# Deeper buffering of gathered expert input rows and expert output rows, with both sets of buffers re-placed over memory whose earlier use is over

A Trainium2 kernel in raw Bass, reviewed for correctness before it was run.

## The reference

~~~python
import numpy as np
import jax
import jax.numpy as jnp
def _softmax(x, axis=-1):
    return jax.nn.softmax(x, axis=axis)
def _gelu(x):
    return jax.nn.gelu(x, approximate=True)
def _silu(x):
    return jax.nn.silu(x)
def _sigmoid(x):
    return jax.nn.sigmoid(x)
def _layernorm(x, axis=-1, eps=1e-05):
    m = jnp.mean(x, axis=axis, keepdims=True)
    v = jnp.var(x, axis=axis, keepdims=True)
    return (x - m) / jnp.sqrt(v + eps)
def _scatter_add(tgt, idx, src, axis=0):
    return tgt.at[idx].add(src)
def _segment_sum(src, seg, n):
    return jax.ops.segment_sum(src, seg, n)
kernel_name = 'mk_prb_d1_jaxref_r8_1775c2'
def setup_inputs(seed: int=0):
    np.random.seed(seed)
    _w = jnp.asarray
    def _L0_attn_setup():
        import jax, jax.numpy as jnp
        import numpy as np
        NUM_HEADS = 8
        NORM_EPS = 1e-05
        def _gla_scan(q, k, v, g):
            B, T, H, Dk = q.shape
            Dv = v.shape[-1]
            qs, ks, vs, gs = [jnp.swapaxes(x, 0, 1) for x in (q, k, v, g)]
            def step(S, inp):
                qt, kt, vt, gt = inp
                S = jnp.exp(gt)[..., None] * S + kt[..., None] * vt[..., None, :]
                ot = jnp.einsum('bhk,bhkv->bhv', qt, S)
                return (S, ot)
            S0 = jnp.zeros((B, H, Dk, Dv), jnp.float32)
            _, o = jax.lax.scan(step, S0, (qs, ks, vs, gs))
            return jnp.swapaxes(o, 0, 1)
        key = jax.random.key(seed)
        ks = jax.random.split(key, 5)
        B, T, D = (4, 256, 128)
        s = 0.02
        return {'hidden_states': jax.random.normal(ks[0], (B, T, D), jnp.float32), 'Wq': jax.random.normal(ks[1], (D, D), jnp.float32) * s, 'Wf': jax.random.normal(ks[2], (D, D), jnp.float32) * s, 'Wi': jax.random.normal(ks[3], (D, D), jnp.float32) * s, 'g_weight': jnp.ones((D,), jnp.float32), 'Wo': jax.random.normal(ks[4], (D, D), jnp.float32) * s}
    _L0_attn_in = _L0_attn_setup()
    def _L0_ffn_setup():
        import jax, jax.numpy as jnp
        import numpy as np
        import math
        MAX_NORM = 0.95
        CURVATURE = 1.0
        TOP_K = 2
        EPS = 1e-07
        def _project_to_ball(x):
            norm = jnp.clip(jnp.linalg.norm(x, axis=-1, keepdims=True), EPS, None)
            scale = jnp.where(norm > MAX_NORM, MAX_NORM / norm, jnp.ones_like(norm))
            return x * scale
        key = jax.random.key(seed)
        ks = jax.random.split(key, 8)
        B, N, D, E, F = (2, 256, 128, 8, 512)
        x = jax.random.normal(ks[0], (B, N, D), dtype=jnp.float32)
        c = jax.random.normal(ks[1], (E, D), dtype=jnp.float32)
        centroids = c / jnp.linalg.norm(c, axis=-1, keepdims=True) * 0.5
        Wp = jax.random.normal(ks[2], (D, D), dtype=jnp.float32) * 0.02
        bp = jnp.zeros((D,), dtype=jnp.float32)
        W1 = jax.random.normal(ks[3], (E, D, F), dtype=jnp.float32) * 0.02
        b1 = jnp.zeros((E, F), dtype=jnp.float32)
        W2 = jax.random.normal(ks[4], (E, F, D), dtype=jnp.float32) * 0.02
        b2 = jnp.zeros((E, D), dtype=jnp.float32)
        return {'x': x, 'centroids': centroids, 'Wp': Wp, 'bp': bp, 'W1': W1, 'b1': b1, 'W2': W2, 'b2': b2}
    _L0_ffn_in = _L0_ffn_setup()
    _d = {'L0_attn_hidden_states': _L0_attn_in['hidden_states'], 'L0_attn_Wq': _L0_attn_in['Wq'], 'L0_attn_Wf': _L0_attn_in['Wf'], 'L0_attn_Wi': _L0_attn_in['Wi'], 'L0_attn_g_weight': _L0_attn_in['g_weight'], 'L0_attn_Wo': _L0_attn_in['Wo'], 'L0_ffn_centroids': _L0_ffn_in['centroids'], 'L0_ffn_Wp': _L0_ffn_in['Wp'], 'L0_ffn_bp': _L0_ffn_in['bp'], 'L0_ffn_W1': _L0_ffn_in['W1'], 'L0_ffn_b1': _L0_ffn_in['b1'], 'L0_ffn_W2': _L0_ffn_in['W2'], 'L0_ffn_b2': _L0_ffn_in['b2']}
    _x0 = _d['L0_attn_hidden_states']
    _d['L0_attn_hidden_states'] = jax.random.normal(jax.random.fold_in(jax.random.key(seed), 1), (8, 256, 128), dtype=_x0.dtype)
    del _x0
    return _d
def reference(L0_attn_hidden_states, L0_attn_Wq, L0_attn_Wf, L0_attn_Wi, L0_attn_g_weight, L0_attn_Wo, L0_ffn_centroids, L0_ffn_Wp, L0_ffn_bp, L0_ffn_W1, L0_ffn_b1, L0_ffn_W2, L0_ffn_b2):
    def _L0_attn_ref(hidden_states, Wq, Wf, Wi, g_weight, Wo):
        import jax, jax.numpy as jnp
        import numpy as np
        NUM_HEADS = 8
        NORM_EPS = 1e-05
        def _gla_scan(q, k, v, g):
            B, T, H, Dk = q.shape
            Dv = v.shape[-1]
            qs, ks, vs, gs = [jnp.swapaxes(x, 0, 1) for x in (q, k, v, g)]
            def step(S, inp):
                qt, kt, vt, gt = inp
                S = jnp.exp(gt)[..., None] * S + kt[..., None] * vt[..., None, :]
                ot = jnp.einsum('bhk,bhkv->bhv', qt, S)
                return (S, ot)
            S0 = jnp.zeros((B, H, Dk, Dv), jnp.float32)
            _, o = jax.lax.scan(step, S0, (qs, ks, vs, gs))
            return jnp.swapaxes(o, 0, 1)
        B, T, D = hidden_states.shape
        H = NUM_HEADS
        q = hidden_states @ Wq
        f = (hidden_states @ Wf).astype(jnp.float32)
        i = hidden_states @ Wi
        q = q * jax.nn.sigmoid(q)
        k = 1.0 - jax.nn.sigmoid(f)
        g = jax.nn.log_sigmoid(f)
        split = lambda x: x.reshape(B, T, H, -1)
        q, k, v, g = (split(q), split(k), split(i), split(g))
        scale = q.shape[-1] ** (-0.5)
        o = _gla_scan(q * scale, k, v, g)
        o = o.reshape(B, T, D)
        o = o * jax.lax.rsqrt(jnp.mean(o * o, axis=-1, keepdims=True) + NORM_EPS)
        o = o * g_weight
        return o @ Wo
    def _L0_ffn_ref(x, centroids, Wp, bp, W1, b1, W2, b2):
        import jax, jax.numpy as jnp
        import numpy as np
        import math
        MAX_NORM = 0.95
        CURVATURE = 1.0
        TOP_K = 2
        EPS = 1e-07
        def _project_to_ball(x):
            norm = jnp.clip(jnp.linalg.norm(x, axis=-1, keepdims=True), EPS, None)
            scale = jnp.where(norm > MAX_NORM, MAX_NORM / norm, jnp.ones_like(norm))
            return x * scale
        B, N, D = x.shape
        E = centroids.shape[0]
        x_hyper = _project_to_ball(x @ Wp + bp)
        c_proj = _project_to_ball(centroids)
        x_norm_sq = jnp.sum(x_hyper * x_hyper, axis=-1)
        c_norm_sq = jnp.sum(c_proj * c_proj, axis=-1)
        x_norm_sq = jnp.clip(x_norm_sq, None, 0.99)
        c_norm_sq = jnp.clip(c_norm_sq, None, 0.99)
        dot = jnp.einsum('bnd,ed->bne', x_hyper, c_proj)
        diff_sq = jnp.maximum(x_norm_sq[..., None] + c_norm_sq - 2.0 * dot, 0.0)
        denom = (1.0 - x_norm_sq)[..., None] * (1.0 - c_norm_sq) + EPS
        arg = jnp.clip(1.0 + 2.0 * diff_sq / denom, 1.0 + EPS, None)
        dist = jnp.arccosh(arg)
        routing_logits = -dist / math.sqrt(CURVATURE)
        top_v, top_i = jax.lax.top_k(routing_logits, TOP_K)
        top_w = jax.nn.softmax(top_v, axis=-1)
        comb = jnp.sum(jax.nn.one_hot(top_i, E, dtype=x.dtype) * top_w[..., None], axis=2)
        h = jax.nn.gelu(jnp.einsum('bnd,edf->bnef', x, W1) + b1, approximate=False)
        y = jnp.einsum('bnef,efd->bned', h, W2) + b2
        out = jnp.einsum('bne,bned->bnd', comb, y)
        return out
    x = L0_attn_hidden_states
    xn = _layernorm(x, axis=-1)
    x = x + _L0_attn_ref(xn, L0_attn_Wq, L0_attn_Wf, L0_attn_Wi, L0_attn_g_weight, L0_attn_Wo) + _L0_ffn_ref(xn, L0_ffn_centroids, L0_ffn_Wp, L0_ffn_bp, L0_ffn_W1, L0_ffn_b1, L0_ffn_W2, L0_ffn_b2)
    return x
_drawn_inputs = setup_inputs
def setup_inputs(seed=0):
    import zlib
    import numpy as np
    out = dict(_drawn_inputs(seed))
    spreads = {'L0_attn_g_weight': (1.0, 0.2),
     'L0_ffn_bp': (0.0, 0.1),
     'L0_ffn_b1': (0.0, 0.459),
     'L0_ffn_b2': (0.0, 0.1)}
    factors = {}
    for name, (base, spread) in spreads.items():
        noise = np.random.default_rng([zlib.crc32(name.encode()), seed]).standard_normal(out[name].shape)
        drawn = base * np.exp(spread * noise) if base else spread * noise
        out[name] = jnp.asarray(drawn.astype(out[name].dtype))
    for name, factor in factors.items():
        out[name] = (out[name] * factor).astype(out[name].dtype)
    return out
~~~

## The kernel before

This version passed the check below.

Parts that the change does not touch are left out, as marked.

~~~python
from contextlib import ExitStack
import numpy as np
import concourse.bass as bass
from concourse import mybir
F32 = mybir.dt.float32
F32R = mybir.dt.float32r
BF16 = mybir.dt.bfloat16
I32 = mybir.dt.int32
U32 = mybir.dt.uint32
ALU = mybir.AluOpType
ACT = mybir.ActivationFunctionType
AX = mybir.AxisListType
P = 128
def gla_and_routed_experts(
    nc: bass.Bass,
    x_in: bass.AP,
    wq_in: bass.AP,
    wf_in: bass.AP,
    wi_in: bass.AP,
    gw_in: bass.AP,
    wo_in: bass.AP,
    cent_in: bass.AP,
    wp_in: bass.AP,
    bp_in: bass.AP,
    w1_in: bass.AP,
    b1_in: bass.AP,
    w2_in: bass.AP,
    b2_in: bass.AP,
    out: bass.AP,
):
    BATCH, T, D = x_in.shape
    H = 8
    DK = D // H
    E, _, F = w1_in.shape
    N = BATCH * T
    NB = N // P
    GB = 2
    G = BATCH // GB
    GT = GB * T
    BPG = GT // P
    TOPK = 2
    PAIRS = TOPK * NB
    TILES = (N * TOPK + E * (P - 1)) // P
    FC = F // P
    BANK = 512
    TP = T + 2
    QUAD = 4
    QUADS = DK // QUAD
    STEPS = G * DK
    LN_EPS = RMS_EPS = 1e-5
    MAX_NORM, BALL_EPS, NORM_CAP = 0.95, 1e-7, 0.99
    ARG_MIN = float(np.float32(1.0) + np.float32(BALL_EPS))
    FAR = 1e30
    RSQRT_GUESS = float(0x5F3759DF)
    NEWTON = 3
    WARM = 8
    QSCALE = float(DK) ** -0.5
    ROWS_OUT = TOPK * N
    SH = P.bit_length() - 1
    assert D == P and GB == 2 and GT == BANK and F == BANK and TILES == 39 and DK * H == D and N & (N - 1) == 0
    STATES = 4
    PRODUCTS = 2 * QUAD
    SPREADS = 8
    LAG = 6
    XRS = 6
    XTS = 3
    W1S = 8
    HGS = 3
    YBS = 4
    PER_TILE = 2 * FC + 1
    UNITS_OF_STEPS, STEPS_OF_UNITS = 20, 3
    FIRST_STEP = 4
    UNITS = (TILES + 1) * PER_TILE
    SUMS_AT = (7, 9, 11, 13)
    VALUES_AT = (9, 11, 13, 15)
    DIAGONALS_FROM = 20
    DV_ROW = 576
    xn_dram = nc.dram_tensor("normalised_rows", (N, D), F32).ap()
    dv_dram = nc.dram_tensor("value_differences", (G, P, DV_ROW), F32).ap()
    ys_dram = nc.dram_tensor("expert_rows_out", (ROWS_OUT, D), F32).ap()
    with ExitStack() as ctx:
        def sb(name, shape, dt=F32):
            return ctx.enter_context(nc.sbuf_tensor(name, shape, dt))
        def sem(name):
            return ctx.enter_context(nc.semaphore(name))
        banks = ctx.enter_context(nc.psum_tensor("banks", [P, 8, BANK], F32))
        bank = [banks[:, i, :] for i in range(8)]
        differences = banks[:, 2:4, :].rearrange("p b t -> p (b t)")[:, BANK - TP:BANK + TP]
        turned_rows = [bank[i][:, 0:P] for i in range(2)]
        expert_out = [bank[2 + i][:, 0:P] for i in range(2)]
        first_out = [bank[6 + i] for i in range(2)]
        added, projected_out = bank[4], bank[5]
        norm2_ps = projected_out[:, 0:BPG]
        x_sb = sb("x_sb", [P, NB, D])
        acc = x_sb
        xn = sb("xn", [P, NB, D])
        xn_t = sb("xn_t", [P, BATCH, T + 3])
        stats = sb("stats", [P, NB, 6])
        mean_var = sb("mean_var", [P, NB, 2])
        var = sb("var", [P, NB])
        rstd = sb("rstd", [P, NB])
        shift = sb("shift", [P, NB])
        halves = sb("halves", [P, NB])
        wq = sb("wq", [P, D])
        wf = sb("wf", [P, D])
        wi = sb("wi", [P, D])
        wi_q = sb("wi_q", [P, D])
        wi_neg = sb("wi_neg", [P, D])
        wp = sb("wp", [P, D])
        wz = sb("wz", [P, D + E + 1])
        wpc_t = sb("wpc_t", [P, D])
        wo = sb("wo", [P, D])
        gwo = sb("gwo", [P, D])
        gwo_q = wo
        gw = sb("gw", [P, 1])
        w1_of = [sb(f"w1_of{i}", [P, F]) for i in range(W1S)]
        w2 = sb("w2", [P, E, FC * D])
        b1_rows = sb("b1_rows", [E * FC, P])
        b1 = sb("b1", [P, E, FC])
        b2 = sb("b2", [P, E, D])
        warm = sb("warm", [P, 1])
        ident = sb("ident", [P, P])
        centre = sb("centre", [P, P])
        turn_q = sb("turn_q", [P, P])
        ones = sb("ones", [P, P])
        before = sb("before", [P, P])
        head_of = sb("head_of", [P, H])
        head_ones = sb("head_ones", [P, D])
        gather = sb("gather", [P, QUADS, QUAD * H])
        iota_e = sb("iota_e", [P, E])
        iota_e8 = sb("iota_e8", [P, E])
        tile_row = sb("tile_row", [1, TILES])
        not_first = sb("not_first", [P, E, NB])
        first_slot = sb("first_slot", [P, TILES, PAIRS], BF16)
        pair_no = sb("pair_no", [P, PAIRS], BF16)
        token_no = sb("token_no", [P, 1])
        q_t = sb("q_t", [P, G, GT])
        x_t = q_t
        gate = sb("gate", [P, BATCH, TP])
        v_t = sb("v_t", [P, G, GT])
        dv = [sb(f"dv{i}", [P, GB, TP]) for i in range(SPREADS)]
        state = [sb(f"state{i}", [P, GB, TP]) for i in range(STATES)]
        dv_rows = [state[g][:].rearrange("p b t -> p (b t)") for g in range(G)]
        qstate = sb("qstate", [P, PRODUCTS, GT])
        q_sum = sb("q_sum", [P, G, GT])
        q_v = q_sum
        o_t = sb("o_t", [P, GT])
        o_sq = sb("o_sq", [P, GT])
        att = sb("att", [P, G - 1, GT])
        rms = sb("rms", [P, 3, NB])
        cent = sb("cent", [E + 1, D])
        cp_bp = sb("cp_bp", [P, E + 1])
        cp_prod = sb("cp_prod", [P, 2 * E + 1])
        zz = sb("zz", [P, NB])
        c_sum = sb("c_sum", [P, 2 * E + 1])
        c_s = sb("c_s", [P, 4, E])
        c_n2 = sb("c_n2", [P, E])
        c_om = sb("c_om", [P, E])
        xnorm = sb("xnorm", [P, NB])
        r_tok = [sb(f"r_tok{i}", [P, NB]) for i in range(8)]
        r_big = [sb(f"r_big{i}", [P, NB, E]) for i in range(7)]
        hot = sb("hot", [P, TOPK, NB, E])
        chosen = sb("chosen", [P, NB, E])
        m12 = sb("m12", [P, TOPK, NB])
        u_a = sb("u_a", [P, TOPK, NB])
        u_b = sb("u_b", [P, TOPK, NB])
        u_c = sb("u_c", [P, TOPK, NB])
        weight = sb("weight", [P, TOPK, NB])
        tot = sb("tot", [P, E, NB])
        inc = sb("inc", [P, E, NB])
        exc = sb("exc", [P, E, NB])
        cnt_i = sb("cnt_i", [P, 2, E], I32)
        pad_f = sb("pad_f", [P, 3, E])
        of_slot = sb("of_slot", [P, TOPK, NB, E])
        pos_f = sb("pos_f", [P, PAIRS])
        pos_i = sb("pos_i", [P, 2, PAIRS], I32)
        lane = sb("lane", [P, PAIRS], BF16)
        slot0 = sb("slot0", [P, PAIRS], BF16)
        in_tile = sb("in_tile", [P, TILES, PAIRS], BF16)
        told = sb("told", [P, 2 * TILES, PAIRS], BF16)
        token_of = sb("token_of", [P, TILES])
        place_f = sb("place_f", [P, TILES])
        place = sb("place", [P, TILES], U32)
        source = sb("source", [P, TILES], U32)
        own_f = sb("own_f", [1, TILES, E])
        own_s = sb("own_s", [1, TILES])
        own = sb("own", [1, TILES + 1], I32)
        xs = [sb(f"xs{i}", [P, D]) for i in range(XRS)]
        xs_t = [sb(f"xs_t{i}", [P, P]) for i in range(XTS)]
        rows_used = xn_t[:].rearrange("p b t -> p (b t)")
        hg = [rows_used[:, i * F:(i + 1) * F] for i in range(HGS)]
        yb = [rows_used[:, HGS * F + i * D:HGS * F + (i + 1) * D] for i in range(YBS)]
        y_rows = sb("y_rows", [P, TOPK, NB, D])
        halves_of_y = y_rows[:].rearrange("p k n d -> p (k n d)").bitcast(BF16)
        lane_no = halves_of_y[:, 0:P * PAIRS].rearrange("p (a k) -> p a k", k=PAIRS)
        in_lane = halves_of_y[:, P * PAIRS:2 * P * PAIRS].rearrange("p (a k) -> p a k", k=PAIRS)
        weigh = xn[:].rearrange("p (k n) d -> p k n d", k=TOPK)
        s_x = [sem(f"s_x{g}") for g in range(G)]
        s_cent = sem("s_cent")
        s_wp = sem("s_wp")
        s_w = sem("s_w")
        s_b1in = sem("s_b1in")
        s_b2 = sem("s_b2")
        s_wo = sem("s_wo")
        s_w2 = sem("s_w2")
        s_const = sem("s_const")
        s_dve = sem("s_dve")
        s_xr = sem("s_xr")
        s_xt = sem("s_xt")
        s_wpp = sem("s_wpp")
        s_wpc = sem("s_wpc")
        s_cpe = sem("s_cpe")
        s_cpt = sem("s_cpt")
        s_csum = sem("s_csum")
        s_cn = sem("s_cn")
        s_cvp = sem("s_cvp")
        s_cv = sem("s_cv")
        s_zp = sem("s_zp")
        s_zq = sem("s_zq")
        s_zread = sem("s_zread")
        s_csr = sem("s_csr")
        s_rstd = sem("s_rstd")
        s_xn = sem("s_xn")
        s_xd = sem("s_xd")
        s_xtp = sem("s_xtp")
        s_xnt = sem("s_xnt")
        s_proj = sem("s_proj")
        s_taken = sem("s_taken")
        s_dvs = [sem(f"s_dvs{g}") for g in range(G)]
        s_dv = [sem(f"s_dv{i}") for i in range(SPREADS)]
        s_b1g = sem("s_b1g")
        s_b1 = sem("s_b1")
        s_gwo = sem("s_gwo")
        s_route = sem("s_route")
        s_rank = sem("s_rank")
        s_tile = sem("s_tile")
        s_told_a = sem("s_told_a")
        s_told_d = sem("s_told_d")
        s_lane = sem("s_lane")
        s_inv = sem("s_inv")
        s_place = sem("s_place")
        s_own = sem("s_own")
        s_weight = sem("s_weight")
        s_diag = sem("s_diag")
        s_scan = sem("s_scan")
        s_qs = sem("s_qs")
        s_red = sem("s_red")
        s_qv = sem("s_qv")
        s_ot = sem("s_ot")
        s_osq = sem("s_osq")
        s_norm = sem("s_norm")
        s_att = sem("s_att")
        s_att_sb = sem("s_att_sb")
        s_mean = sem("s_mean")
        s_rms = sem("s_rms")
        s_acc = sem("s_acc")
        s_xs = [sem(f"s_xs{i}") for i in range(XRS)]
        s_b2f = sem("s_b2f")
        s_w1of = [sem(f"s_w1of{i}") for i in range(W1S)]
# ... lines 260 to 265 left out
        s_yb = sem("s_yb")
        s_ys = [sem(f"s_ys{i}") for i in range(YBS)]
        s_yg = [sem(f"s_yg{g}") for g in range(G)]
        s_ysum = sem("s_ysum")
# ... lines 270 to 284 left out
        PROJ = [("d", 0, 2), ("f", 0, 4), ("d", 1, 2), ("f", 1, 5), ("d", 2, 2), ("f", 2, 6), ("d", 3, 2), ("f", 3, 4)]
        PROJ += [("q", g, (5, 6, 4, 5)[g]) for g in range(G)]
        PROJ += [("i", g, (6, 4, 5, 6)[g]) for g in range(G)]
        PROJ += [("s", g, 5) for g in range(G)]
        RC = E + 1
        bp = cp_bp[:, E:E + 1]
        Z_BANK, PER_BANK, Z_BANKS = 2, 3, 6
# ... lines 292 to 299 left out
        def taken(kind, g):
            return 1 + [k for k, (a, b, _) in enumerate(PROJ) if (a, b) == (kind, g)][0]
        def last_in_bank(k):
            earlier = [m for m in range(k) if PROJ[m][2] == PROJ[k][2]]
            return 1 + earlier[-1] if earlier else 0
        def first_of(j):
            return j % QUAD * QUADS * H + j // QUAD * H
        def units_by(n):
            return min(max(n - FIRST_STEP + 1, 0) * UNITS_OF_STEPS // STEPS_OF_UNITS, UNITS)
        def slot_after(n):
            return -(-units_by(n) // PER_TILE)
        def second_layer_step(t):
            return [n for n in range(STEPS) if units_by(n) >= (t + 1) * PER_TILE + 2 * FC][0]
        def expert_registers(engine, name, first, last):
            regs = [engine.alloc_register(f"{name}_{t}") for t in range(first, last)]
            engine.load(regs, own[0:1, first:last])
            return [engine.snap(r, min_val=0, max_val=E - 1) for r in regs]
        EACH_LOAD = 8
        RSQRT_STEPS = 2 + 3 * NEWTON
        EARLY = G - 1
        LAST_GATHER_AT, ADD_AT, OUTPUT_AT, NORMS_AT, MEAN_AT = 1, 2, 3, 6, 8
        FINISH_EACH = 2
        BY_PE, LAST = (0, 1), (3, 2)
        made = {}
        block = ctx.enter_context(nc.Block())
        @block.gpsimd
        def _(pool):
            V = nc.gpsimd
            count = [0]
            def link(ins, name=None):
                count[0] += 1
                ins.then_inc(s_const, 1)
                pool.wait_ge(s_const, count[0])
                if name:
                    made[name] = count[0]
            link(V.memset(ones[:], 1.0), "ones")
            link(V.memset(ident[:], 0.0))
            link(V.affine_select(out=ident[:], in_=ident[:], compare_op=ALU.not_equal, fill=1.0,
                                 base=0, pattern=[[-1, P]], channel_multiplier=1), "ident")
            link(V.tensor_scalar(centre[:], ident[:], 1.0 / D, None, ALU.subtract), "centre")
            link(V.memset(xn_t[:, :, 0:1], 0.0))
            link(V.memset(xn_t[:, :, T + 1:T + 3], 0.0))
            link(V.memset(gate[:, :, 0:1], 0.0))
            link(V.memset(gate[:, :, T + 1:TP], 0.0), "edges")
            link(V.iota(first_slot[:], [[P, TILES], [0, PAIRS]], base=0, channel_multiplier=0, allow_small_or_imprecise_dtypes=True))
            link(V.iota(lane_no, [[1, P], [0, PAIRS]], base=0, channel_multiplier=0, allow_small_or_imprecise_dtypes=True))
            pool.wait_ge(s_w, 48)
            link(V.tensor_copy(in_quads(wi_q[:]), by_quad(wi[:])))
            link(V.tensor_scalar(wi_neg[:], wi_q[:], -1.0, None, ALU.mult), "weights")
            link(V.affine_select(out=before[:], in_=ones[:], compare_op=ALU.is_gt, fill=0.0,
                                 base=0, pattern=[[1, P]], channel_multiplier=-1), "before")
            link(V.iota(iota_e[:], [[1, E]], base=0, channel_multiplier=0, allow_small_or_imprecise_dtypes=True))
            link(V.iota(iota_e8[:], [[1, E]], base=E, channel_multiplier=0, allow_small_or_imprecise_dtypes=True))
            link(V.iota(tile_row[:], [[P, TILES]], base=0, channel_multiplier=0, allow_small_or_imprecise_dtypes=True))
            link(V.memset(not_first[:], 1.0))
            link(V.memset(not_first[:, :, 0], 0.0), "routing")
            link(V.iota(token_no[:], [[0, 1]], base=P, channel_multiplier=-1, allow_small_or_imprecise_dtypes=True))
            link(V.iota(pair_no[:], [[-1, PAIRS]], base=PAIRS - 1, channel_multiplier=0, allow_small_or_imprecise_dtypes=True), "slots")
            link(V.tensor_copy(in_quads(turn_q[:]), by_quad(ident[:])))
            pool.wait_ge(s_wo, 32)
            link(V.tensor_scalar(gwo[:], wo[:], gw[:, 0:1], None, ALU.mult), "gwo")
            link(V.memset(head_of[:], QSCALE))
            link(V.affine_select(out=head_of[:], in_=head_of[:], compare_op=ALU.is_ge,
                                 fill=0.0, base=0, pattern=[[-DK, H]], channel_multiplier=1))
            link(V.affine_select(out=head_of[:], in_=head_of[:], compare_op=ALU.is_ge,
                                 fill=0.0, base=DK - 1, pattern=[[DK, H]], channel_multiplier=-1))
            link(V.tensor_copy(head_ones[:].rearrange("p (r h) -> p r h", h=H),
                               head_of[:].unsqueeze(1).to_broadcast([P, DK, H])), "head_ones")
            link(V.memset(gather[:], 0.0))
            for q in range(QUADS):
                link(V.tensor_copy(gather[:, q, q * H:(q + 1) * H], head_of[:]), "gather")
            def fetch_rows(t):
                if t >= XRS:
                    pool.wait_ge(s_tr, t - XRS + 1)
                V.indirect_dma_start(
                    out=xs[t % XRS][:], out_offset=None, in_=xn_dram,
                    in_offset=bass.IndirectOffsetOnAxis(ap=source[:, t:t + 1], axis=0)).then_inc(s_xs[t % XRS], 16)
            last_row = pool.alloc_register("last_row")
            limit = pool.alloc_register("limit")
            pool.reg_mov(last_row, ROWS_OUT - 1)
            def return_rows(t):
                pool.wait_ge(s_yb, t + 1)
                pool.reg_add(limit, last_row, 0)
                V.indirect_dma_start(
                    out=ys_dram, out_offset=bass.IndirectOffsetOnAxis(ap=place[:, t:t + 1], axis=0),
                    in_=yb[t % YBS], in_offset=None, bounds_check=pool.snap(limit, min_val=0, max_val=ROWS_OUT - 1),
                    oob_is_err=False).then_inc(s_ys[t % YBS], 16)
            def values(g):
                pool.wait_ge(s_taken, taken("s", g))
                V.tensor_tensor(q_v[:, g, :], q_sum[:, g, :], v_t[:, g, :], ALU.mult).then_inc(s_qv, 1)
            pool.wait_ge(s_xd, 16 * G)
            pool.wait_ge(s_place, 1)
            for t in range(XRS):
                fetch_rows(t)
            sent = 0
            for n in range(STEPS):
                if n in VALUES_AT:
                    values(VALUES_AT.index(n))
                while sent < TILES and second_layer_step(sent) < n:
                    if sent + XRS < TILES:
                        fetch_rows(sent + XRS)
                    return_rows(sent)
                    sent += 1
            for t in range(sent, TILES):
                if t + XRS < TILES:
                    fetch_rows(t + XRS)
                return_rows(t)
        @block.sync
        def _(sp):
            for g in range(G):
                sp.dma_start(x_sb[:, tiles_of(g), :], x_rows[:, tiles_of(g), :]).then_inc(s_x[g], 16)
            sp.dma_start(wi[:], wi_in).then_inc(s_w, 16)
            sp.dma_start(wf[:], wf_in).then_inc(s_w, 16)
            sp.dma_start(wq[:], wq_in).then_inc(s_w, 16)
            sp.dma_start(wo[:], wo_in).then_inc(s_wo, 16)
            sp.dma_start(gw[:], gw_in.rearrange("(p o) -> p o", o=1)).then_inc(s_wo, 16)
            sp.dma_start(b1_rows[:], b1_in.rearrange("e (c p) -> (e c) p", p=P)).then_inc(s_b1in, 16)
            sp.wait_ge(s_x[G - 1], 16)
            sp.dma_start(w2[:].rearrange("p e (c d) -> p e c d", c=FC),
                         w2_in.rearrange("e (c p) d -> p e c d", p=P)).then_inc(s_w2, 16)
            def send_rows(g):
                sp.wait_ge(s_xn, g + 1)
                sp.dma_start(xn_rows[:, tiles_of(g), :], xn[:, tiles_of(g), :]).then_inc(s_xd, 16)
            def send_differences(g):
                sp.wait_ge(s_taken, taken("d", g))
                sp.dma_start(dv_dram[g, :, 0:GB * TP], dv_rows[g]).then_inc(s_dvs[g], 16)
            def load_differences(n):
                g, j = n // DK, n % DK
                if n % DK == 0:
                    sp.wait_ge(s_dvs[g], 16)
                if n >= SPREADS:
                    sp.wait_ge(s_scan, n - SPREADS + 1)
                sp.dma_start(dv[n % SPREADS][:].rearrange("p b t -> p (b t)"),
                             bass.AP(tensor=dv_dram.tensor, offset=(g * P + first_of(j)) * DV_ROW,
                                     ap=[[DV_ROW, H], [0, DK], [1, GB * TP]])).then_inc(s_dv[n % SPREADS], 16)
            send_rows(0)
            send_rows(1)
            send_differences(0)
            send_rows(2)
            send_differences(1)
            for n in range(SPREADS):
                load_differences(n)
            send_rows(3)
            sp.dma_start(b2[:], b2_in.unsqueeze(0).to_broadcast([P, E, D])).then_inc(s_b2, 16)
            send_differences(2)
            send_differences(3)
            def load_w1(t, e):
                sp.dma_start(w1_of[t % W1S][:], w1_in[bass.ds(e, 1), :, :].rearrange("o d f -> (o d) f")).then_inc(s_w1of[t % W1S], 16)
            sp.wait_ge(s_own, 1)
            owner = []
            for n in range(SPREADS, STEPS):
                while len(owner) < TILES and len(owner) < slot_after(n - SPREADS - LAG) + W1S:
                    t = len(owner)
                    if t % EACH_LOAD == 0:
                        loaded = expert_registers(sp, "w1_of", t, min(t + EACH_LOAD, TILES))
                    owner.append(loaded[t % EACH_LOAD])
                    if t >= W1S:
                        sp.wait_ge(s_l1, t - W1S + 1)
                    load_w1(t, owner[t])
                load_differences(n)
            for u in range(YBS):
                sp.wait_ge(s_ys[u], 16 * len(range(u, TILES, YBS)))
            ys_rows = ys_dram.rearrange("(k n p) d -> p k n d", k=TOPK, p=P)
            for g in (3, 0, 1, 2):
                for k in range(TOPK):
                    sp.dma_start(y_rows[:, k, tiles_of(g), :], ys_rows[:, k, tiles_of(g), :]).then_inc(s_yg[g], 16)
            for k, g in enumerate(LAST):
                sp.wait_ge(s_last, k + 1)
                sp.dma_start(out_rows[:, tiles_of(g), :], acc[:, tiles_of(g), :]).then_inc(s_out, 16)
            sp.wait_ge(s_out, 16 * (G - len(BY_PE)))
            sp.wait_ge(s_out_a, 16 * len(BY_PE))
        @block.scalar
        def _(act):
            A = nc.scalar
# ... lines 474 to 507 left out
                act.wait_ge(s_xtp, g + 1)
                A.copy(channels(g), bank[g % 2][:].rearrange("p (b t) -> p b t", b=GB)).then_inc(s_xnt, 1)
            def take(kind, g):
                k = taken(kind, g) - 1
                b = PROJ[k][2]
                act.wait_ge(s_proj, k + 1)
                rows = bank[b][:].rearrange("p (b t) -> p b t", b=GB)
                if kind == "d":
                    A.copy(dv_rows[g], differences).then_inc(s_taken, 1)
                elif kind == "i":
                    A.copy(v_t[:, g, :], bank[b][:]).then_inc(s_taken, 1)
                elif kind == "f":
                    A.activation(gate[:, batches_of(g), 1:T + 1], rows, ACT.Sigmoid).then_inc(s_taken, 1)
                elif kind == "q":
                    A.activation(q_t[:, g, :], bank[b][:], ACT.Silu).then_inc(s_taken, 1)
                else:
                    A.copy(q_sum[:, g, :], bank[b][:]).then_inc(s_taken, 1)
            act.wait_ge(s_rstd, 1)
            normalise(0)
            normalise(1)
            act.wait_ge(s_const, made["edges"])
            channel_major(0)
            normalise(2)
            channel_major(1)
            take("d", 0)
            take("f", 0)
            normalise(3)
            channel_major(2)
            take("d", 1)
            take("f", 1)
            channel_major(3)
            take("d", 2)
            take("f", 2)
            take("d", 3)
            take("f", 3)
            take("q", 0)
            take("q", 1)
            act.wait_ge(s_const, made["slots"])
            act.wait_ge(s_tile, 1)
            A.activation(told[:, 0:TILES, :], in_tile[:], ACT.Copy, scale=token_no[:, 0:1]).then_inc(s_told_a, 1)
            act.wait_ge(s_b1g, 1)
            A.copy(b1[:].rearrange("p e c -> p (e c)"), bank[1][:, 0:E * FC]).then_inc(s_b1, 1)
            A.copy(gwo_q[:], bank[1][:, P:P + D]).then_inc(s_gwo, 1)
            take("q", 2)
            take("q", 3)
            for g in range(G):
                take("i", g)
            def turned(t):
                act.wait_ge(s_tr, t + 1)
                if t >= XTS:
                    act.wait_ge(s_l1, t - XTS + 1)
                A.copy(xs_t[t % XTS][:], turned_rows[t % 2]).then_inc(s_xst, 1)
            def gelu(t, e):
                act.wait_ge(s_l1, t + 1)
                if t >= HGS:
                    act.wait_ge(s_l2, t - HGS + 1)
                for c in range(FC):
                    last = A.activation(hg[t % HGS][:, c * P:(c + 1) * P], first_out[t % 2][:, c * P:(c + 1) * P], ACT.Gelu,
                                        bias=b1[:, bass.ds(e, 1), c:c + 1].rearrange("p o c -> p (o c)"))
                last.then_inc(s_hg, 1)
            def bias(t, e):
                if t >= 2:
                    act.wait_ge(s_yb, t - 1)
                A.copy(expert_out[t % 2], b2[:, bass.ds(e, 1), :].rearrange("p o d -> p (o d)")).then_inc(s_b2f, 1)
            def expert_rows(t):
                act.wait_ge(s_l2, t + 1)
                if t >= YBS:
                    act.wait_ge(s_ys[t % YBS], 16 * (t // YBS))
                A.copy(yb[t % YBS], expert_out[t % 2]).then_inc(s_yb, 1)
            def squares(g):
                act.wait_ge(s_ot, g + 1)
                if g > 0:
                    act.wait_ge(s_norm, g)
                A.activation(o_sq[:], o_t[:], ACT.Square).then_inc(s_osq, 1)
            def attended(g):
                act.wait_ge(s_att, g + 1)
                A.copy(att[:, g, :], projected_out[:]).then_inc(s_att_sb, 1)
            def weights_on_diagonals(i):
                for k in range(TOPK):
                    A.activation(weigh[:, k, i, :], ident[:], ACT.Copy, scale=weight[:, k, i:i + 1]).then_inc(s_diag, 1)
            act.wait_ge(s_own, 1)
            act.wait_ge(s_b2, 16)
            owner = []
            def expert_of(t):
                if t == len(owner):
                    owner.extend(expert_registers(act, "b_of", t, min(t + EACH_LOAD, TILES)))
                return owner[t]
            act.wait_ge(s_primed, 1)
            bias(0, expert_of(0))
            bias(1, expert_of(1))
            turned(0)
            turned(1)
            for s in range(TILES + 1):
                for g in range(G):
                    if s == slot_after(SUMS_AT[g]):
                        take("s", g)
                for g in range(EARLY):
                    if s == slot_after((g + 1) * DK + LAST_GATHER_AT):
                        squares(g)
                    if s == slot_after((g + 1) * DK + OUTPUT_AT):
                        attended(g)
                if s == DIAGONALS_FROM:
                    act.wait_ge(s_weight, 1)
                    act.wait_ge(s_xd, 16 * G)
                if 0 <= s - DIAGONALS_FROM < BPG * len(BY_PE):
                    weights_on_diagonals(s - DIAGONALS_FROM)
                if s < TILES:
                    gelu(s, expert_of(s))
                if s > 0:
                    expert_rows(s - 1)
                    if s + 1 < TILES:
                        bias(s + 1, expert_of(s + 1))
                if s + 2 < TILES:
                    turned(s + 2)
            for g in BY_PE:
                act.wait_ge(s_ysum, g + 1)
                A.copy(acc[:, tiles_of(g), :].rearrange("p n d -> p (n d)"), bank[g][:]).then_inc(s_fin, 1)
                act.wait_ge(s_fin, g + 1)
                act.dma_start(out_rows[:, tiles_of(g), :], acc[:, tiles_of(g), :]).then_inc(s_out_a, 16)
        @block.tensor
        def _(pe):
            M = nc.tensor
            pe.wait_ge(s_const, made["ones"])
            for _ in range(WARM):
                M.matmul(bank[6][:, 0:P], ones[:], ones[:], start=True, stop=True)
            pe.wait_ge(s_const, made["ident"])
            def turn_raw(g):
                pe.wait_ge(s_x[g], 16)
                if g >= 2:
                    pe.wait_ge(s_xt, g - 1)
                for j in range(BPG):
                    last = M.transpose(bank[g % 2][:, j * P:(j + 1) * P], x_sb[:, g * BPG + j, :], ident[:])
                last.then_inc(s_xr, 1)
# ... lines 641 to 675 left out
            def project(kind, g):
                k = taken(kind, g) - 1
                b = PROJ[k][2]
                if last_in_bank(k):
                    pe.wait_ge(s_taken, last_in_bank(k))
                if kind == "d":
                    pe.wait_ge(s_xnt, g + 1)
# ... lines 683 to 687 left out
                elif kind == "s":
                    pe.wait_ge(s_taken, taken("q", g))
                    M.matmul(bank[b][:], head_ones[:], q_t[:, g, :], start=True, stop=True).then_inc(s_proj, 1)
                else:
# ... lines 692 to 730 left out
            def output(g):
                pe.wait_ge(s_ot, g + 1)
                if g == 0:
                    pe.wait_ge(s_taken, len(PROJ))
                else:
                    pe.wait_ge(s_att_sb, g)
# ... lines 737 to 747 left out
            for h in range(TOPK):
                pe.wait_ge(s_lane, h + 1)
                for k in range(h * NB, (h + 1) * NB):
                    last = M.matmul(bank[7][:, 0:2 * TILES], in_lane[:, :, k], told[:, :, k], start=(k == 0), stop=(k == PAIRS - 1))
            last.then_inc(s_inv, 1)
            project("q", 2)
            project("q", 3)
            for g in range(G):
                project("i", g)
            def expert_turn(t):
                if t >= 2:
                    pe.wait_ge(s_xst, t - 1)
                pe.wait_ge(s_xs[t % XRS], 16 * (t // XRS + 1))
                M.transpose(turned_rows[t % 2], xs[t % XRS][:], ident[:]).then_inc(s_tr, 1)
            def first_layer(t, c):
                if c == 0:
# ... lines 764 to 771 left out
            def second_layer(t, e, c):
                if c == 0:
                    pe.wait_ge(s_hg, t + 1)
                    pe.wait_ge(s_b2f, t + 1)
                ins = M.matmul(expert_out[t % 2], hg[t % HGS][:, c * P:(c + 1) * P],
                               w2[:, bass.ds(e, 1), c * D:(c + 1) * D].rearrange("p o f -> p (o f)"),
                               start=False, stop=(c == FC - 1), skip_group_check=True)
# ... lines 779 to 781 left out
            def unit(u):
# ... lines 783 to 786 left out
                elif part < 2 * FC:
                    if s > 0:
                        if s - 1 == len(owner):
                            owner.extend(expert_registers(pe, "w2_of", s - 1, min(s - 1 + EACH_LOAD, TILES)))
                        second_layer(s - 1, owner[s - 1], part - FC)
# ... lines 792 to 795 left out
            for n in range(STEPS):
                if n == FIRST_STEP:
                    pe.wait_ge(s_taken, taken("i", G - 1))
                    pe.wait_ge(s_own, 1)
                    pe.wait_ge(s_b1, 1)
# ... lines 801 to 824 left out
            norms(G - 1, added[:, 0:BPG])
            pe.wait_ge(s_diag, TOPK * BPG * len(BY_PE))
            for g in BY_PE:
                pe.wait_ge(s_acc, g + 1)
# ... lines 829 to 837 left out
        def _(dve):
            V = nc.vector
# ... lines 840 to 1019 left out
            dve.wait_ge(s_tile, 1)
            V.tensor_tensor(told[:, TILES:2 * TILES, :], in_tile[:], pair_no[:].unsqueeze(1).to_broadcast([P, TILES, PAIRS]), ALU.mult).then_inc(s_told_d, 1)
            lanes(0)
            lanes(1)
# ... lines 1024 to 1027 left out
            def places():
                dve.wait_ge(s_inv, 1)
                link(V.tensor_copy(token_of[:], bank[7][:, 0:TILES]))
                link(V.scalar_tensor_tensor(out=place_f[:], in0=bank[7][:, TILES:2 * TILES], scalar=-float(P), in1=token_of[:], op0=ALU.mult, op1=ALU.subtract))
                link(V.tensor_scalar(place[:], place_f[:], float(ROWS_OUT), None, ALU.add))
                V.tensor_scalar(source[:], place[:], N - 1, None, ALU.bitwise_and).then_inc(s_place, 1)
            def scan(n):
                g = n // DK
                dve.wait_ge(s_dv[n % SPREADS], 16 * (n // SPREADS + 1))
                dve.wait_ge(s_taken, taken("f", g))
                if n < G:
                    dve.wait_ge(s_dvs[n], 16)
# ... lines 1040 to 1044 left out
            def times_q(n):
                g = n // DK
                dve.wait_ge(s_scan, n + 1)
                dve.wait_ge(s_taken, taken("q", g))
                if n >= PRODUCTS:
                    dve.wait_ge(s_red, n // QUAD - 1)
# ... lines 1051 to 1128 left out
_INS = ["L0_attn_hidden_states", "L0_attn_Wq", "L0_attn_Wf", "L0_attn_Wi", "L0_attn_g_weight", "L0_attn_Wo",
        "L0_ffn_centroids", "L0_ffn_Wp", "L0_ffn_bp", "L0_ffn_W1", "L0_ffn_b1", "L0_ffn_W2", "L0_ffn_b2"]
def kernel(**inputs):
# ... lines 1132 to 1137 left out
    for name in _INS:
        a = _np.ascontiguousarray(inputs[name])
        arrays[f"in_{name}_dram"] = a
        args.append(nc.dram_tensor(f"in_{name}_dram", a.shape, _mybir.dt.from_np(a.dtype), kind="ExternalInput").ap())
    shape = inputs["L0_attn_hidden_states"].shape
    args.append(nc.dram_tensor("out_0_dram", shape, _mybir.dt.float32, kind="ExternalOutput").ap())
# ... lines 1144 to 1147 left out
~~~

## The change

The change gives the routed-expert pipeline more slack against DMA latency: ten buffers instead of six for gathered token rows, and eight instead of four for expert output rows on their way to DRAM. No SBUF is added. The four extra row buffers take the tail of `xn_t`, which held the output rows before, and the output rows move into `told`, viewed as fp32. New waits hold back the first use of each reused region until its earlier contents are no longer needed, and GpSimd fetches the four extra rows at `FIRST_STEP`.

~~~diff
--- before.py
+++ after.py
@@ -61,13 +61,13 @@
     STATES = 4
     PRODUCTS = 2 * QUAD
     SPREADS = 8
     LAG = 6
-    XRS = 6
+    XRS = 10
     XTS = 3
     W1S = 8
     HGS = 3
-    YBS = 4
+    YBS = 8
     PER_TILE = 2 * FC + 1
     UNITS_OF_STEPS, STEPS_OF_UNITS = 20, 3
     FIRST_STEP = 4
     UNITS = (TILES + 1) * PER_TILE
@@ -184,13 +184,16 @@
         source = sb("source", [P, TILES], U32)
         own_f = sb("own_f", [1, TILES, E])
         own_s = sb("own_s", [1, TILES])
         own = sb("own", [1, TILES + 1], I32)
-        xs = [sb(f"xs{i}", [P, D]) for i in range(XRS)]
+        XRS_OWN = 6
+        xs = [sb(f"xs{i}", [P, D]) for i in range(XRS_OWN)]
         xs_t = [sb(f"xs_t{i}", [P, P]) for i in range(XTS)]
         rows_used = xn_t[:].rearrange("p b t -> p (b t)")
         hg = [rows_used[:, i * F:(i + 1) * F] for i in range(HGS)]
-        yb = [rows_used[:, HGS * F + i * D:HGS * F + (i + 1) * D] for i in range(YBS)]
+        xs += [rows_used[:, HGS * F + i * D:HGS * F + (i + 1) * D] for i in range(XRS - XRS_OWN)]
+        told_used = told[:].rearrange("p a k -> p (a k)").bitcast(F32)
+        yb = [told_used[:, i * D:(i + 1) * D] for i in range(YBS)]
         y_rows = sb("y_rows", [P, TOPK, NB, D])
         halves_of_y = y_rows[:].rearrange("p k n d -> p (k n d)").bitcast(BF16)
         lane_no = halves_of_y[:, 0:P * PAIRS].rearrange("p (a k) -> p a k", k=PAIRS)
         in_lane = halves_of_y[:, P * PAIRS:2 * P * PAIRS].rearrange("p (a k) -> p a k", k=PAIRS)
@@ -368,8 +371,10 @@
             link(V.memset(gather[:], 0.0))
             for q in range(QUADS):
                 link(V.tensor_copy(gather[:, q, q * H:(q + 1) * H], head_of[:]), "gather")
             def fetch_rows(t):
+                if t == XRS_OWN:
+                    pool.wait_ge(s_taken, len(PROJ))
                 if t >= XRS:
                     pool.wait_ge(s_tr, t - XRS + 1)
                 V.indirect_dma_start(
                     out=xs[t % XRS][:], out_offset=None, in_=xn_dram,
@@ -388,12 +393,15 @@
                 pool.wait_ge(s_taken, taken("s", g))
                 V.tensor_tensor(q_v[:, g, :], q_sum[:, g, :], v_t[:, g, :], ALU.mult).then_inc(s_qv, 1)
             pool.wait_ge(s_xd, 16 * G)
             pool.wait_ge(s_place, 1)
-            for t in range(XRS):
+            for t in range(XRS_OWN):
                 fetch_rows(t)
             sent = 0
             for n in range(STEPS):
+                if n == FIRST_STEP:
+                    for t in range(XRS_OWN, XRS):
+                        fetch_rows(t)
                 if n in VALUES_AT:
                     values(VALUES_AT.index(n))
                 while sent < TILES and second_layer_step(sent) < n:
                     if sent + XRS < TILES:
@@ -570,8 +578,10 @@
                     act.wait_ge(s_yb, t - 1)
                 A.copy(expert_out[t % 2], b2[:, bass.ds(e, 1), :].rearrange("p o d -> p (o d)")).then_inc(s_b2f, 1)
             def expert_rows(t):
                 act.wait_ge(s_l2, t + 1)
+                if t == 0:
+                    act.wait_ge(s_inv, 1)
                 if t >= YBS:
                     act.wait_ge(s_ys[t % YBS], 16 * (t // YBS))
                 A.copy(yb[t % YBS], expert_out[t % 2]).then_inc(s_yb, 1)
             def squares(g):
~~~

## The check

The check is the build for the chip, then a run in the instruction-level simulator with its race detector on. The run must end, and the outputs must be finite and agree with the reference within bounds. The ways it can end:

A. it passes
B. a data race: two accesses to the same memory (SBUF, PSUM or DRAM) that nothing orders, a PSUM bank conflict among them
C. a semaphore race: a wait that different increments can meet, or an increment or clear that is not ordered with a wait and can change what the wait sees
D. deadlock or hang: instructions wait on each other for ever, whether the build finds the cycle, the simulator stops, or the run times out
E. NaN or inf turns up in an output or on the way
F. wrong values: finite, but they differ from the reference by more than the check allows
G. a read of memory that was never written or still holds another tile's data, or an access out of bounds
H. the build refuses the kernel: no space, an operand or instruction that the hardware rules do not allow, or a check of the builder such as low-precision accumulation
I. the chip stops the program with an error

## The review, before the run

**Sizes and views.** `PAIRS` is 32 and `TILES` is 39, so `told` holds 78 × 32 = 2496 bf16 values, or 1248 fp32. Eight `yb` views need 1024, so they fit. `rows_used` has 8 × 259 = 2072 columns. `HGS * F` is 1536 and four more row buffers end at 2048, so they fit. The bf16 row sizes around `told` are multiples of 4 bytes, so the fp32 view is aligned. Eight more semaphores are created, far below 256 in total on the visible list.

**`told` reused as `yb`.** ACT and DVE write `told`, and PE reads it in the inversion matmuls that end in `last.then_inc(s_inv, 1)`. ACT now waits for `s_inv` before `expert_rows(0)`, and later calls follow in ACT order. Reuse of a slot is held by `act.wait_ge(s_ys[t % YBS], 16 * (t // YBS))`, which matches one 16-increment per `return_rows`. The final drain in SP counts with `range(u, TILES, YBS)`, which adapts to eight. Safe.

**`xs` slots.** `expert_turn(t)` waits for `s_xs[t % XRS]` at `16 * (t // XRS + 1)`. A refill waits for `s_tr >= t - XRS + 1`. The counts agree for ten slots, and each slot has its own semaphore. Safe.

**`xn_t` tail reused as `xs[6..9]`.** The projections read `xn_t`, so the fetch must follow the last of them. The last ones in `PROJ` that read it are the `"i"` entries. PE itself uses `pe.wait_ge(s_taken, taken("i", G - 1))` at `FIRST_STEP`, which is 16. The new Pool wait is `pool.wait_ge(s_taken, len(PROJ))`, and `PROJ` has 4 d + 4 f + 4 q + 4 i + 4 s = 20 entries. The `"s"` projections read `q_t`, not `xn_t`. This wait deserves the least trust.

**When `s_taken` reaches 20.** ACT runs `take("s", g)` inside its tile loop, at `s == slot_after(SUMS_AT[g])`.
- `units_by(7)` = 4·20//3 = 26, so slot 3.
- `units_by(9)` = 40, so slot 5.
- `units_by(11)` = 53, so slot 6.
- `units_by(13)` = 66, so slot 8.

The twentieth increment therefore comes at trip 8 of the ACT loop.

**What ACT needs to get there.** Each trip with `s + 2 < TILES` ends with `turned(s + 2)`. At s = 4 this is `turned(6)`, which does `act.wait_ge(s_tr, 7)`. The seventh increment is PE's `expert_turn(6)`, which waits for `s_xs[6]` at 16. Only `fetch_rows(6)` can raise that semaphore to 16, and Pool issues it after the wait for 20. Before `turned(6)` ACT has done only `take("s", 0)`, so `s_taken` stands at 17.

The cycle is closed: Pool waits for ACT's trips 5, 6 and 8; ACT waits in trip 4 for PE's seventh transpose; PE waits for the row that Pool has not fetched. Nothing else in the shown code raises `s_taken` past 17 or `s_xs[6]` to 16. The six rows fetched before the loop carry ACT through `turned(5)` at s = 3 and no further.

Pool is also stopped before `return_rows(0)` and `values(0)`, so output scatters and the products behind `s_qv` stop too. The earlier version fetched row 6 in the step loop without any wait on the sums, so it had no such edge.

**Other outcomes.** The new waits hold back the first use of each reused region, so no new race appears before the stop. The arithmetic is unchanged and every reused buffer is written before it is read. The build sees legal shapes, and the raw semaphore waits are ordinary instructions; the stop shows when the waits are executed.

Chances: A 3%, B 2%, C 1%, D 91%, E 0%, F 1%, G 1%, H 1%, I 0%.
Forecast: D

## The result

The version deadlocked.

~~~text
DeadlockException: Deadlock detected!
simulate(): machine quiescent with 8 timeline(s) still parked — deadlock:
  core 0 I-1319: parked on SemWait { wait: SyncWait { sync_type: semaphore, id: 192, ant_name: Some("s_tr"), wait_mode: sem_ge_imm, wait_value: Some(7), wait_reg: None }, receive_overhead_ns: 4 }
  core 0 I-141: parked on SemWait { wait: SyncWait { sync_type: semaphore, id: 133, ant_name: Some("s_taken"), wait_mode: sem_ge_imm, wait_value: Some(20), wait_reg: None }, receive_overhead_ns: 8 }
  core 0 I-3329: parked on DeviceAcquire { device: Engine { engine: PE, component: WAIT_STAGE }, role: OTHER, parts: DeviceParts { mask: 65535, mode: 0 } }
  core 0 I-3329: parked on SemWait { wait: SyncWait { sync_type: semaphore, id: 178, ant_name: Some("s_xs6"), wait_mode: sem_ge_imm, wait_value: Some(16), wait_reg: None }, receive_overhead_ns: 29 }
  core 0 I-3332: parked on DeviceAcquire { device: Engine { engine: PE, component: WAIT_STAGE }, role: OTHER, parts: DeviceParts { mask: 65535, mode: 0 } }
  core 0 I-5390: parked on SemWait { wait: SyncWait { sync_type: semaphore, id: 162, ant_name: Some("s_red"), wait_mode: sem_ge_imm, wait_value: Some(3), wait_reg: None }, receive_overhead_ns: 7 }
  core 0 I-5393: parked on DeviceAcquire { device: Engine { engine: DVE, component: WAIT_STAGE }, role: OTHER, parts: DeviceParts { mask: 65535, mode: 0 } }
  core 0 I-5946: parked on SemWait { wait: SyncWait { sync_type: semaphore, id: 194, ant_name: Some("s_l1"), wait_mode: sem_ge_imm, wait_value: Some(6), wait_reg: None }, receive_overhead_ns: 0 }
  Core 0: ACT waits for PE, PE waits for PL, PL waits for ACT.
  Core 0: ACT is stuck at I-1319 (EventSemaphore, just before kernel.py:567): s_tr (Sem192) is 6 and must be >= 7. PE I-3329 (Matmult, kernel.py:771) would add 1, but PE is stuck at it; 32 more instructions would add to it.
  Core 0: PE is stuck at I-3329 (Matmult, kernel.py:771): s_xs6 (Sem178) is 0 and must be >= 16. PL I-142 (DMACopy, kernel.py:379) would add 16, but comes 1 instruction after I-141, where PL is stuck; 3 more instructions would add to it.
  Core 0: PL is stuck at I-141 (RegisterMove, just before kernel.py:379): s_taken (Sem133) is 17 and must be >= 20. ACT I-1322 (TensorCopy, kernel.py:532) would add 1, but comes 2 instructions after I-1319, where ACT is stuck; 2 more instructions would add to it.
  Core 0: DVE is stuck at I-5390 (TensorTensor, kernel.py:1061): s_red (Sem162) is 2 and must be >= 3. PE I-3423 (Matmult, kernel.py:738) would add 1, but comes 40 instructions after I-3329, where PE is stuck; 13 more instructions would add to it.
[cut]
~~~

## The repair

A later version passed the same check. Against the failing version:

~~~diff
--- before.py
+++ after.py
@@ -367,19 +367,19 @@
             link(V.affine_select(out=head_of[:], in_=head_of[:], compare_op=ALU.is_ge,
                                  fill=0.0, base=DK - 1, pattern=[[DK, H]], channel_multiplier=-1))
             link(V.tensor_copy(head_ones[:].rearrange("p (r h) -> p r h", h=H),
                                head_of[:].unsqueeze(1).to_broadcast([P, DK, H])), "head_ones")
             link(V.memset(gather[:], 0.0))
             for q in range(QUADS):
                 link(V.tensor_copy(gather[:, q, q * H:(q + 1) * H], head_of[:]), "gather")
             def fetch_rows(t):
                 if t == XRS_OWN:
-                    pool.wait_ge(s_taken, len(PROJ))
+                    pool.wait_ge(s_taken, taken("i", G - 1))
                 if t >= XRS:
                     pool.wait_ge(s_tr, t - XRS + 1)
                 V.indirect_dma_start(
                     out=xs[t % XRS][:], out_offset=None, in_=xn_dram,
                     in_offset=bass.IndirectOffsetOnAxis(ap=source[:, t:t + 1], axis=0)).then_inc(s_xs[t % XRS], 16)
             last_row = pool.alloc_register("last_row")
             limit = pool.alloc_register("limit")
             pool.reg_mov(last_row, ROWS_OUT - 1)
             def return_rows(t):
~~~

## Why

The fault is the wait added in `fetch_rows`: `pool.wait_ge(s_taken, len(PROJ))`. `PROJ` holds 4 "d", 4 "f", 4 "q", 4 "i" and 4 "s" entries, so the wait asks for 20. The region it protects, the tail of `xn_t`, is finished with at 16, when the last "i" projection has been taken. The four "s" projections visibly read `head_ones` and `q_t`, not `xn_t`.

Increments 17 to 20 come from `take("s", g)`, which ACT runs inside its expert loop at `s == slot_after(SUMS_AT[g])`. With `units_by(n) = (n - 3) * 20 // 3` and `PER_TILE = 9`, the four steps 7, 9, 11 and 13 give 26, 40, 53 and 66 units, hence trips 3, 5, 6 and 8.

The three parties in code order:
- Pool fetches rows 0 to 5. At `n == FIRST_STEP` it calls `fetch_rows(6)`, where the wait for 20 stands ahead of the DMA that raises `s_xs[6]`.
- ACT takes all "i" projections before the loop, so `s_taken` is 16. In trip 3 it runs `take("s", 0)`, giving 17, and ends with `turned(5)`. Trip 4 has no take and ends with `turned(6)`, which does `act.wait_ge(s_tr, t + 1)`, that is 7. The next take is in trip 5, behind it.
- PE finishes `expert_turn(0)` to `expert_turn(5)`, so `s_tr` is 6. `expert_turn(6)` waits for `s_xs[6]` to reach 16 before the transpose that would make `s_tr` 7.

So ACT waits for PE, PE for Pool, and Pool for ACT. The tool prints these numbers: `s_tr` 6 of 7, `s_xs6` 0 of 16, `s_taken` 17 of 20. Its remaining counts agree too. The 32 further increments of `s_tr` are rows 7 to 38. The 3 further ones of `s_xs6` are rows 16, 26 and 36. The 2 further ones of `s_taken` after the next copy are the last two sums.

DVE is parked on `s_red`, and the increment it lacks comes behind PE's stuck transpose. The timeline parked on `s_l1` at 6 is named in the list without an explanation. That value fits SP's `sp.wait_ge(s_l1, t - W1S + 1)` at t = 13, though the message as cut does not name the engine. Neither is part of the printed cycle.

The repair changes one line: the wait becomes `taken("i", G - 1)`, which is 16. ACT makes that increment before `turned(0)`, and PE issues the "i" projections before its step loop, so Pool's edge no longer leads to anything that needs row 6. This is a cure: the wait is still there and still follows the last "i" projection. The repaired version passed with the race detector on, so 16 also suffices for the ordering that detector follows.

The move of `yb` into `told`, the `s_inv` wait in `expert_rows`, the split into `XRS_OWN` and the fetches at `FIRST_STEP` are all kept. They were not the cause.

The evidence does not show whether deeper buffering makes the kernel faster. Issuing the extra fetches only after the last sum would not have helped either: row 6 would still come after trip 8 while ACT needs it in trip 4 (not run).

## On a chip

A chip would very probably hang too: Pool, PE and ACT would each sit on a semaphore that only the next one in the ring can raise, and no timing changes that. This rests on the code, and on the Trainium skill's "Debugging Trainium Hangs", which lists an unsatisfiable set of semaphore waits among the usual causes of a kernel hang and gives an execution timeout as how a hang is reported. It was not run on a chip.

## The review in hindsight

The review forecast D and named the cycle the tool printed, with the same values: `s_taken` at 17, `s_tr` short of 7, `s_xs[6]` never raised. The deciding step was to ask when the twentieth increment happens, not only whether 20 is late enough to be safe. It worked out trips 3, 5, 6 and 8 for the sums and set them against `turned(6)` in trip 4.

It also noted that PE guards the same point with `taken("i", G - 1)`, that this is 16, and that the "s" projections read `q_t`. That is the repair, although the review did not state it as one.

One side remark holds as written but leaves something out. The semaphore total was called "far below 256 in total on the visible list", and that list creates 105, though it has gaps. The tool's ids show that the numbering does not start at 0: `s_taken` is the 34th on the list and has id 133, so fewer ids may be left than the count alone suggests. The kernel did build, and the remark had no bearing on the forecast.

## What to carry to other kernels

When a wait is added to protect a reused buffer, name the last access to the old contents on each engine, and look for the increments that show those accesses complete, rather than for the end of the whole counter. A wait that is stricter than needed is not automatically safe. For every increment up to the count waited for, find where its engine raises it, and check that this engine does not first need what the waiting engine has yet to issue. When prefetches are made deeper, follow the first item of the new slots through every engine, trip by trip.
